# A change to a kernel

A Trainium2 kernel in raw Bass. Each change is traced through the code before it is run; then its result is given, and at the end why.

## The reference

~~~python
import numpy as np
import jax
import jax.numpy as jnp
def _softmax(x, axis=-1):
    return jax.nn.softmax(x, axis=axis)
def _gelu(x):
    return jax.nn.gelu(x, approximate=True)
def _silu(x):
    return jax.nn.silu(x)
def _sigmoid(x):
    return jax.nn.sigmoid(x)
def _layernorm(x, axis=-1, eps=1e-05):
    m = jnp.mean(x, axis=axis, keepdims=True)
    v = jnp.var(x, axis=axis, keepdims=True)
    return (x - m) / jnp.sqrt(v + eps)
def _scatter_add(tgt, idx, src, axis=0):
    return tgt.at[idx].add(src)
def _segment_sum(src, seg, n):
    return jax.ops.segment_sum(src, seg, n)
kernel_name = 'mk_adj_resnorm_d1_adj_r2_84101d'
def setup_inputs(seed: int=0):
    np.random.seed(seed)
    _w = jnp.asarray
    def _rec_inputs():
        import jax
        import jax.numpy as jnp
        _gk = jax.random.key(seed)
        x = -0.0005207 + 1.001 * jax.random.normal(jax.random.fold_in(_gk, 1), (4096, 128), jnp.float32)
        _a = jax.random.bernoulli(jax.random.fold_in(_gk, 2), 0.00195312, (4096, 4096))
        _a = jnp.logical_or(_a, jnp.swapaxes(_a, -1, -2))
        _a = jnp.logical_or(_a, jnp.eye(4096, dtype=bool))
        _af = _a.astype(jnp.float32)
        _af = _af * jax.random.uniform(jax.random.fold_in(_gk, 3), (4096, 4096), jnp.float32, 0.05, 5.41998)
        adj = _af
        return (x, adj)
    x, adj = _rec_inputs()
    def _L0_gnn_setup():
        import jax, jax.numpy as jnp
        import numpy as np
        N = 4096
        C = 128
        key = jax.random.key(seed)
        k1, k2, k3 = jax.random.split(key, 3)
        x = jax.random.normal(k1, (N, C), dtype=jnp.float32)
        evals = jax.random.uniform(k2, (N,), dtype=jnp.float32)
        evecs = jax.random.normal(k3, (N, N), dtype=jnp.float32)
        t = jnp.ones((1,), dtype=jnp.float32)
        return {'x': x, 'evals': evals, 'evecs': evecs, 't': t}
    _L0_gnn_all = _L0_gnn_setup()
    _L0_gnn_in = {k: v for k, v in _L0_gnn_all.items() if k in ('evals', 't')}
    del _L0_gnn_all
    return {'x': x, 'adj': adj, 'L0_gnn_evals': _L0_gnn_in['evals'], 'L0_gnn_t': _L0_gnn_in['t']}
def reference(x, adj, L0_gnn_evals, L0_gnn_t):
    import jax
    import jax.numpy as jnp
    def _L0_gnn_ref(x, evals, evecs, t):
        import jax, jax.numpy as jnp
        import numpy as np
        N = 4096
        C = 128
        t_eff = jnp.clip(t[0], 1e-08, None)
        x_spec = jnp.einsum('nk,nc->kc', evecs, x)
        coefs = jnp.exp(-evals * t_eff)[:, None]
        out = jnp.einsum('nk,kc->nc', evecs, coefs * x_spec)
        return out
    x = _layernorm(x + _L0_gnn_ref(x, L0_gnn_evals, adj, L0_gnn_t), axis=-1)
    return x
_drawn_inputs = setup_inputs
def setup_inputs(seed=0):
    import zlib
    import numpy as np
    out = dict(_drawn_inputs(seed))
    spreads = {}
    factors = {}
    for name, (base, spread) in spreads.items():
        noise = np.random.default_rng([zlib.crc32(name.encode()), seed]).standard_normal(out[name].shape)
        drawn = base * np.exp(spread * noise) if base else spread * noise
        out[name] = jnp.asarray(drawn.astype(out[name].dtype))
    for name, factor in factors.items():
        out[name] = (out[name] * factor).astype(out[name].dtype)
    return out
~~~

## The kernel

This version passes the check below. Lines that stand in the diff are not repeated here, as marked.

~~~python
from contextlib import ExitStack
import concourse.bass as bass
from concourse import mybir
F32 = mybir.dt.float32
F32R = mybir.dt.float32r
ACT = mybir.ActivationFunctionType
ALU = mybir.AluOpType
P = 128
SQ = 32
N = 4096
C = 128
KB = 512
JT = KB // P
PAIR = 2 * P
GROUP = 2 * PAIR
BLOCKS = N // KB
# ... lines 17 to 25 stand in the diff
        def sb(name, shape, dt=F32):
            return ctx.enter_context(nc.sbuf_tensor(name, shape, dt))
        def pb(name, shape):
            return ctx.enter_context(nc.psum_tensor(name, shape, F32))
        def sem(name):
            return ctx.enter_context(nc.semaphore(name))
        raw = sb("raw", [P, RAW, 2 * KB])
        a_hi = sb("a_hi", [P, 2, 2 * KB], F32R)
        a_lo = sb("a_lo", [P, 2, 2 * KB], F32R)
        x_hi = sb("x_hi", [P, N // P * C], F32R)
        x_lo = sb("x_lo", [P, N // P * C], F32R)
        at_hi = sb("at_hi", [P, JT, QUARTERS * GROUP], F32R)
        at_lo = sb("at_lo", [P, JT, QUARTERS * GROUP], F32R)
        b_raw = sb("b_raw", [P, 2, 2 * KB])
# ... lines 40 to 45 stand in the diff
        y_lo = sb("y_lo", [P, JT, C], F32R)
        outT = sb("outT", [P, N])
        ident = sb("ident", [P, P])
        coef = sb("coef", [P, N // P])
        t_col = sb("t_col", [P, 1])
        neg_t = sb("neg_t", [P, 1])
        stat6 = sb("stat6", [P, 4, 6])
        mean_var = sb("mean_var", [P, 2, 4, 2])
        var_eps = sb("var_eps", [P, 2, 4])
        std = sb("std", [P, 2, 4])
        rstd = sb("rstd", [P, 2, 4])
        shift = sb("shift", [P, 2, 4])
        ps_spec = pb("ps_spec", [P, KB])
        ps_y = pb("ps_y", [P, JT, C])
        ps_t = pb("ps_t", [P, 2, JT, PAIR])
        ps_out = pb("ps_out", [P, 2, GROUP])
        identity_zeroed = sem("identity_zeroed")
        identity_ready = sem("identity_ready")
        evals_loaded = sem("evals_loaded")
        t_loaded = sem("t_loaded")
# ... lines 66 to 72 stand in the diff
        hi_ready = sem("hi_ready")
        lo_v_ready = sem("lo_v_ready")
        lo_g_ready = sem("lo_g_ready")
        spec_done = sem("spec_done")
        turned = [sem(f"turned{k}") for k in range(2)]
# ... lines 78 to 86 stand in the diff
        y_hi_ready = sem("y_hi_ready")
        y_ready = sem("y_ready")
# ... lines 89 to 95 stand in the diff
        std_ready = sem("std_ready")
        rstd_ready = sem("rstd_ready")
        norm_ready = sem("norm_ready")
        normed = sem("normed")
        stored = sem("stored")
        adj_pairs = adj.rearrange("(r t p) k -> r p t k", t=2, p=P)
        adj_strips = adj.rearrange("(r s n) k -> r n s k", s=PAIR // SQ, n=SQ)
        x_quarters = x.rearrange("(g m p) c -> g p m c", g=QUARTERS, p=P)
        out_groups = out.rearrange("(g m p) c -> g p m c", m=GROUP // P, p=P)
        XQ = N // QUARTERS // P * C
        x_stage = [b_raw[:, 0], b_raw[:, 1],
                   b_sq[:, 0].rearrange("p j n -> p (j n)"), b_sq[:, 1].rearrange("p j n -> p (j n)")]
        def k_tiles(cols):
# ... lines 109 to 116 stand in the diff
                if unroll:
                    for q in range(QUARTERS - 1):
                        quarter(b, q, first, last, False)
                else:
                    with eng.Fori(0, QUARTERS - 1) as q:
                        quarter(b, q, first, last, False)
                quarter(b, QUARTERS - 1, first, last, True)
            one(0, True, False)
            with eng.Fori(1, BLOCKS - 1) as b:
                one(b, False, False)
            one(BLOCKS - 1, False, True)
        block = ctx.enter_context(nc.Block())
        @block.sync
        def _(sp):
            def load_pair(i, b, q):
# ... lines 132 to 143 stand in the diff
                        sp.wait_ge(b_turned, u * 2 + (i - 9))
                        load_strips(i, u // QUARTERS - 1, u % QUARTERS)
                    sp.wait_ge(lo_v_ready, u * 4 + (i - 3))
                    sp.wait_ge(lo_g_ready, u * 4 + (i - 3))
                    if i < 2:
                        sp.wait_ge(turned[i], u)
                    load_pair(i, u // QUARTERS, u % QUARTERS)
            def load_x(n):
                sp.dma_start(x_stage[n].rearrange("p (m c) -> p m c", c=C), x_quarters[n])\
                    .then_inc(x_loaded[n], 16)
            for i in range(RAW):
                load_pair(i, 0, 0)
                if i == 0:
                    load_x(0)
            load_x(1)
            load_quarter(1, strips=False)
            load_x(2)
# ... lines 161 to 167 stand in the diff
                if i < 2:
                    sp.wait_ge(turned[i], QUARTERS)
                sp.wait_ge(lo_v_ready, 4 * QUARTERS + i - 3)
                sp.wait_ge(lo_g_ready, 4 * QUARTERS + i - 3)
                load_pair(i, 1, 0)
# ... lines 173 to 204 stand in the diff
            def split_strips(b, q, k):
                act.wait_ge(b_turned, b * 8 + q * 2 + (k - 7))
                if k == 0:
                    act.wait_ge(group_added, b * GROUPS + q * 2)
                nc.scalar.activation(bt_hi[:, :, k * PAIR:(k + 1) * PAIR], b_sq[:, k], ACT.Copy)\
                    .then_inc(bt_hi_ready, 1)
# ... lines 211 to 218 stand in the diff
                    if i >= 2:
                        act.wait_ge(turned[i - 2], b * QUARTERS + q + 1)
                        if i == 2 and not first:
                            act.wait_ge(group_done, (b - 1) * GROUPS + q * 2 + 1)
                        nc.scalar.activation(at_hi[:, :, bass.ds(q * GROUP + (i - 2) * PAIR, PAIR)],
                                             ps_t[:, i - 2], ACT.Copy).then_inc(at_hi_ready, 1)
                    if end and i == 3:
                        act.wait_ge(spec_done, b * 16 + 16)
# ... lines 227 to 271 stand in the diff
                quarter(0, q, True, False, q == QUARTERS - 1)
            with pool.Fori(1, BLOCKS - 1) as b:
                with pool.Fori(0, QUARTERS) as q:
# ... lines 275 to 303 stand in the diff
                scale = coef[:, bass.ds((b - 1) * JT, JT)].unsqueeze(2).to_broadcast([P, JT, C])
                nc.vector.tensor_tensor(y_full, ps_y[:], scale, ALU.mult).then_inc(y_full_ready, 1)
            def split_y(b):
                dve.wait_ge(y_full_ready, b)
                nc.vector.tensor_copy(y_hi[:], y_full).then_inc(y_hi_ready, 1)
                dve.wait_ge(y_hi_ready, b)
                nc.vector.tensor_tensor(y_lo[:], y_full, y_hi[:].bitcast(F32), ALU.subtract).then_inc(y_ready, 1)
            def add_group(b, g, bank):
                dve.wait_ge(group_done, (b - 1) * GROUPS + g + 1)
                dve.wait_ge(group_added, b * GROUPS + g - (GROUPS - 1))
                sums = outT[:, bass.ds(g * GROUP, GROUP)]
                nc.vector.tensor_tensor(sums, sums, ps_out[:, bank], ALU.add).then_inc(group_added, 1)
            def turn_strips(b, q, k, begins=False):
# ... lines 317 to 324 stand in the diff
            def begin(b, first):
                if not first:
                    split_y(b)
# ... lines 328 to 340 stand in the diff
                        dve.wait_ge(at_hi_ready, b * 8 + q * 2 + (i - 1))
                        cols = bass.ds(q * GROUP + (i - 2) * PAIR, PAIR)
                        nc.vector.tensor_tensor(at_lo[:, :, cols], ps_t[:, i - 2], at_hi[:, :, cols].bitcast(F32),
                                                ALU.subtract).then_inc(at_lo_ready, 1)
                    if end and i == 3:
                        turn_strips(b, q + 1, 1, begins=first)
                        if not first:
                            add_group(b, q * 2 + 1, 1)
                        make_y(b + 1)
                        if not last:
                            low_ahead(i)
                        continue
                    if not (last and end and i >= 2):
                        low_ahead(i)
                    if first and i == 1 and not end:
                        round_x(q + 1)
                    if i >= 2 and not (first and not end):
                        turn_strips(b, q + 1, i - 2, begins=first)
                    if i == 3 and not first:
                        add_group(b, q * 2 + 1, 1)
            for q in range(QUARTERS):
                quarter(0, q, True, False, q == QUARTERS - 1)
            with dve.Fori(1, BLOCKS - 1) as b:
                begin(b, False)
                with dve.Fori(0, QUARTERS - 1) as q:
                    quarter(b, q, False, False, False)
                quarter(b, QUARTERS - 1, False, False, True)
            begin(BLOCKS - 1, False)
            with dve.Fori(0, QUARTERS - 1) as q:
# ... lines 370 to 383 stand in the diff
                for m in range(4):
                    s = nc.vector.bn_aggr(mean_var[:, g % 2, m, :], stat6[:, m, :])
                s.then_inc(mean_ready, 1)
            def row_var_eps(g):
                dve.wait_ge(mean_ready, g + 1)
                nc.vector.tensor_scalar_add(var_eps[:, g % 2], mean_var[:, g % 2, :, 1], EPS).then_inc(var_ready, 1)
            def row_rstd(g):
                dve.wait_ge(std_ready, g + 1)
                if g >= 2:
                    dve.wait_ge(normed, g - 1)
                nc.vector.reciprocal(rstd[:, g % 2], std[:, g % 2]).then_inc(rstd_ready, 1)
            def row_shift(g):
                dve.wait_ge(rstd_ready, g + 1)
# ... lines 397 to 419 stand in the diff
        def _(pe):
            pe.wait_ge(identity_ready, 1)
            def turn_pair(i):
                for n in range(2):
                    tile = k_tiles(raw[:, i, n * KB:(n + 1) * KB])
                    for j in range(JT):
                        last = nc.tensor.transpose(ps_t[:, i, j, n * P:(n + 1) * P], tile[:, j], ident[:])
                last.then_inc(turned[i], 1)
            def spectrum(b, q, i):
                count = b * 16 + q * 4 + (i + 1)
                if isinstance(b, int) and b == 0:
# ... lines 431 to 467 stand in the diff
            def turn_spectrum(b):
                pe.wait_ge(xspec_ready, b)
# ... lines 470 to 475 stand in the diff
            def begin(b, first):
                if not first:
                    turn_spectrum(b)
# ... lines 479 to 484 stand in the diff
                    if i >= 2 and not (last and end):
                        pe.wait_ge(raw_loaded[i - 2], (b * QUARTERS + q + 2) * 16)
                        pe.wait_ge(at_lo_ready, b * 8 + q * 2 + (i - 1))
# ... lines 488 to 506 stand in the diff
    import numpy as np
    import concourse.bacc as bacc
    from concourse.bass_utils import run_bass_kernel_spmd
    nc = bacc.Bacc("TRN2", target_bir_lowering=False, num_devices=1)
    arrays, args = {}, []
    for name in _INS:
        a = np.ascontiguousarray(inputs[name])
        arrays[f"in_{name}"] = a
        args.append(nc.dram_tensor(f"in_{name}", a.shape, mybir.dt.from_np(a.dtype), kind="ExternalInput").ap())
    result = nc.dram_tensor("out_0", (N, C), F32, kind="ExternalOutput").ap()
    build(nc, *args, result)
    return run_bass_kernel_spmd(nc, [arrays], core_ids=[0]).results[0]["out_0"]
~~~

## The check

Each version is built for the chip and then run in the instruction-level simulator with its race detector on. The run must end, and the outputs must be finite and agree with the reference within bounds. A version can fail by a data race, a semaphore race, a deadlock, NaN or inf, wrong values, a read of memory that it has not written, or a refusal by the build. The simulator fills memory that was never written with NaN and refuses most reads of bytes that still belong to an earlier tile. The race detector takes semaphore waits and drains, with what follows from them, as order. Queue order serves between TensorE's matmuls and transposes, except in the row-tile case below; on another engine it does not order a compute instruction's write after an earlier compute instruction's read, whatever the distance. It also counts as data races, when nothing orders them, two engines on one PSUM bank and 32-partition quadrant, reads included; two matmuls from different row tiles of one tiling mode into one bank and quadrant; and two Pool instructions in which different Q7 cores both read or both write the same 16 partitions, the cores being counted from each operand's start partition. A wait on an engine's compute instruction covers its earlier compute instructions. Most reads of SBUF or PSUM bytes last written under another tensor's name are refused, padding included.

## Change 1, to the kernel above

~~~diff
--- before.py
+++ after.py
@@ -17,9 +17,12 @@
 GROUPS = N // GROUP
 QUARTERS = GROUPS // 2
 RAW = 4
+ROW_SLOTS = 4
 V_COLS = 448
 EPS = 1e-5
 T_MIN = 1e-8
+ODD_AT = [2, 4, 6, 7]
+LAST_ORDER = [0, 2, 1, 4, 3, 6, 5, 7]
 def build(nc, x, adj, evals, t, out):
     ctx = ExitStack()
     with ctx:
@@ -40,6 +43,8 @@
         b_sq = sb("b_sq", [P, 2, JT, PAIR])
         bt_hi = sb("bt_hi", [P, JT, GROUP], F32R)
         bt_lo = sb("bt_lo", [P, JT, GROUP], F32R)
+        bt_hi_pairs = bt_hi[:].rearrange("p (i j) n -> p i (j n)", i=2)
+        bt_lo_pairs = bt_lo[:].rearrange("p (i j) n -> p i (j n)", i=2)
         xspec = sb("xspec", [P, KB])
         y_full = xspec[:].rearrange("p (j c) -> p j c", c=C)
         y_hi = sb("y_hi", [P, JT, C], F32R)
@@ -66,7 +71,7 @@
         neg_t_ready = sem("neg_t_ready")
         coef_ready = sem("coef_ready")
         x_loaded = [sem(f"x_loaded{n}") for n in range(QUARTERS)]
-        x_back = [sem(f"x_back{n}") for n in range(QUARTERS)]
+        x_turned = sem("x_turned")
         x_hi_ready = sem("x_hi_ready")
         x_lo_ready = sem("x_lo_ready")
         raw_loaded = [sem(f"raw_loaded{i}") for i in range(RAW)]
@@ -78,9 +83,10 @@
         at_hi_ready = sem("at_hi_ready")
         at_lo_ready = sem("at_lo_ready")
         b_loaded = [sem(f"b_loaded{k}") for k in range(2)]
+        c_loaded = [sem(f"c_loaded{k}") for k in range(2)]
         b_turned = sem("b_turned")
         bt_hi_ready = sem("bt_hi_ready")
-        bt_lo_ready = sem("bt_lo_ready")
+        bt_lo_ready = [sem(f"bt_lo_ready{k}") for k in range(2)]
         xspec_ready = sem("xspec_ready")
         xspec_turned = sem("xspec_turned")
         y_full_ready = sem("y_full_ready")
@@ -89,7 +95,6 @@
         group_done = sem("group_done")
         group_added = sem("group_added")
         rows_turned = sem("rows_turned")
-        rows_ready = sem("rows_ready")
         stats_ready = sem("stats_ready")
         mean_ready = sem("mean_ready")
         var_ready = sem("var_ready")
@@ -109,8 +114,19 @@
             return cols.rearrange("p (k j) -> p j k", j=JT)
         def final_bank(g):
             return ps_t[:, (g // 2) % 2, 2 * (g % 2):2 * (g % 2) + 2, :].rearrange("p j n -> p (j n)")
-        def rows(g):
-            return raw[:, g // 2, (g % 2) * GROUP:(g % 2 + 1) * GROUP]
+        def rows(s):
+            return raw[:, 2 + s // 2 % 2, (s % 2) * GROUP:(s % 2 + 1) * GROUP]
+        def a_slot(i, first):
+            i = i % 4 if first else i % 2
+            if i < 2:
+                return a_hi[:, i], a_lo[:, i]
+            return bt_hi_pairs[:, i - 2], bt_lo_pairs[:, i - 2]
+        def strips_slot(o, k):
+            return (raw if o % 2 else b_raw)[:, k]
+        def odd_parts(o):
+            if o % 2 == 0:
+                return bt_hi[:], bt_lo[:]
+            return tuple(m[:].rearrange("p i (j n) -> p (i j) n", n=GROUP) for m in (a_hi, a_lo))
         def over_blocks(eng, begin, quarter, unroll=False):
             def one(b, first, last):
                 begin(b, first)
@@ -132,12 +148,13 @@
                 sp.dma_start(raw[:, i].rearrange("p (t k) -> p t k", t=2),
                              adj_pairs[bass.ds(q * 4 + i, 1), :, :, bass.ds(b * KB, KB)]
                              .rearrange("r p t k -> p (r t) k")).then_inc(raw_loaded[i], 16)
-            def load_strips(k, b, q):
+            def load_strips(k, b, q, slot=None, loaded=b_loaded):
+                slot = b_raw[:, k] if slot is None else slot
                 strips = adj_strips[bass.ds(q * 4 + 2 + k, 1), :, :, bass.ds(b * KB, KB)]
                 for a in range(P // SQ):
                     src = strips[:, :, :, a * P:(a + 1) * P]
-                    sp.dma_start(b_raw[a * SQ:(a + 1) * SQ, k].rearrange("n (s c) -> n s c", c=P),
-                                 src.rearrange("r n s c -> n (r s) c")).then_inc(b_loaded[k], 16)
+                    sp.dma_start(slot[a * SQ:(a + 1) * SQ].rearrange("n (s c) -> n s c", c=P),
+                                 src.rearrange("r n s c -> n (r s) c")).then_inc(loaded[k], 16)
             def load_quarter(u, strips=True):
                 for i in range(RAW):
                     if i < 2 and strips:
@@ -161,7 +178,8 @@
             load_x(3)
             load_quarter(2, strips=False)
             load_quarter(3, strips=False)
-            sp.wait_ge(x_lo_ready, 2)
+            sp.wait_ge(x_lo_ready, QUARTERS // 2)
+            sp.wait_ge(x_turned, GROUPS // 2)
             for k in range(2):
                 load_strips(k, 0, 0)
             for i in range(RAW):
@@ -173,32 +191,31 @@
             with sp.Fori(QUARTERS + 1, BLOCKS * QUARTERS) as u:
                 load_quarter(u)
             last = BLOCKS * QUARTERS
-            for u in range(last, last + QUARTERS):
+            for o in range(QUARTERS):
                 for k in range(2):
-                    sp.wait_ge(b_turned, u * 2 + (k - 9))
-                    load_strips(k, BLOCKS - 1, u % QUARTERS)
-                if u == last:
-                    for n in range(QUARTERS):
-                        if n < 2:
-                            sp.wait_ge(turned[n], u)
-                        sp.wait_ge(lo_v_ready, u * 4 + (n - 3))
-                        sp.wait_ge(lo_g_ready, u * 4 + (n - 3))
-                        sp.dma_start(raw[:, n].rearrange("p (m c) -> p m c", c=C), x_quarters[n])\
-                            .then_inc(x_back[n], 16)
-            for g in range(GROUPS):
-                sp.wait_ge(normed, g + 1)
-                sp.dma_start(out_groups[g], rows(g).rearrange("p (m c) -> p m c", c=C)).then_inc(stored, 16)
+                    if o == 1:
+                        sp.wait_ge(lo_v_ready, last * 4 + (k - 3))
+                        sp.wait_ge(lo_g_ready, last * 4 + (k - 3))
+                        sp.wait_ge(turned[k], last)
+                    else:
+                        before = last + o - (1 if o == 0 else 2)
+                        sp.wait_ge(b_turned, (before - QUARTERS) * 2 + k + 1)
+                    load_strips(k, BLOCKS - 1, o, strips_slot(o, k), c_loaded if o % 2 else b_loaded)
+            for s in range(GROUPS):
+                sp.wait_ge(normed, s + 1)
+                sp.dma_start(out_groups[LAST_ORDER[s]], rows(s).rearrange("p (m c) -> p m c", c=C))\
+                    .then_inc(stored, 16)
             sp.wait_ge(stored, 16 * GROUPS)
         @block.scalar
         def _(act):
             act.dma_start(coef[:].rearrange("p (b j) -> p b j", j=JT),
                           evals.rearrange("(b p j) -> p b j", p=P, j=JT)).then_inc(evals_loaded, 16)
             act.dma_start(t_col[:], t.rearrange("(a b) -> a b", a=1).to_broadcast([P, 1])).then_inc(t_loaded, 16)
-            def round_pair(i):
-                nc.scalar.activation(a_hi[:, i % 2], raw[:, i % RAW], ACT.Copy).then_inc(hi_ready, 1)
+            def round_pair(i, first):
+                nc.scalar.activation(a_slot(i, first)[0], raw[:, i % RAW], ACT.Copy).then_inc(hi_ready, 1)
             for i in range(2):
                 act.wait_ge(raw_loaded[i], 16)
-                round_pair(i)
+                round_pair(i, True)
             act.wait_ge(evals_loaded, 16)
             act.wait_ge(neg_t_ready, 1)
             nc.scalar.activation(coef[:], coef[:], ACT.Exp, scale=neg_t[:]).then_inc(coef_ready, 1)
@@ -211,8 +228,11 @@
             def quarter(b, q, first, last, end):
                 def round_ahead(i):
                     act.wait_ge(raw_loaded[(i + 2) % RAW], (b * QUARTERS + q + (i + 2) // RAW + 1) * 16)
-                    act.wait_ge(spec_done, b * 16 + q * 4 + (i + 1))
-                    round_pair(i + 2)
+                    if not first:
+                        act.wait_ge(spec_done, b * 16 + q * 4 + (i + 1))
+                    elif q * 4 + i >= 2:
+                        act.wait_ge(spec_done, q * 4 + i - 1)
+                    round_pair(i + 2, first)
                 for i in range(4):
                     if i < 2 and not first:
                         split_strips(b, q, i)
@@ -227,45 +247,70 @@
                         nc.scalar.activation(xspec[:], ps_spec[:], ACT.Copy).then_inc(xspec_ready, 1)
                     if not (last and end and i >= 2):
                         round_ahead(i)
-            over_blocks(act, lambda b, first: None, quarter)
-            for g in range(GROUPS + 2):
-                if g % 2 == 0 and g < GROUPS:
-                    for k in range(2):
-                        split_strips(BLOCKS, g // 2, k)
-                if g < 2:
-                    continue
-                n = g - 2
-                act.wait_ge(var_ready, n + 1)
-                nc.scalar.activation(std[:, n % 2], var_eps[:, n % 2], ACT.Sqrt).then_inc(std_ready, 1)
-                act.wait_ge(norm_ready, n + 1)
+                    if first and i < 2:
+                        g = 2 * q + i
+                        act.wait_ge(x_turned, g + 1)
+                        nc.scalar.activation(outT[:, g * GROUP:(g + 1) * GROUP], ps_out[:, i], ACT.Copy)\
+                            .then_inc(group_added, 1)
+            for q in range(QUARTERS):
+                quarter(0, q, True, False, q == QUARTERS - 1)
+            with act.Fori(1, BLOCKS - 1) as b:
+                with act.Fori(0, QUARTERS - 1) as q:
+                    quarter(b, q, False, False, False)
+                quarter(b, QUARTERS - 1, False, False, True)
+            with act.Fori(0, QUARTERS - 1) as q:
+                quarter(BLOCKS - 1, q, False, True, False)
+            quarter(BLOCKS - 1, QUARTERS - 1, False, True, True)
+            def odd_hi(o):
+                if o == 0:
+                    act.wait_ge(group_done, (BLOCKS - 1) * GROUPS)
+                elif o >= 2:
+                    act.wait_ge(group_done, (BLOCKS - 1) * GROUPS + ODD_AT[o - 2] + 1)
+                for k in range(2):
+                    act.wait_ge(b_turned, (BLOCKS - 1) * 8 + o * 2 + k + 1)
+                    nc.scalar.activation(odd_parts(o)[0][:, :, k * PAIR:(k + 1) * PAIR], b_sq[:, k], ACT.Copy)\
+                        .then_inc(bt_hi_ready, 1)
+            def normalise(s):
+                act.wait_ge(norm_ready, s + 1)
+                if s >= ROW_SLOTS:
+                    act.wait_ge(stored, 16 * (s - ROW_SLOTS + 1))
                 for m in range(4):
-                    row = nc.scalar.activation(rows(n)[:, m * C:(m + 1) * C], rows(n)[:, m * C:(m + 1) * C],
-                                               ACT.Identity, bias=shift[:, n % 2, m:m + 1],
-                                               scale=rstd[:, n % 2, m:m + 1])
+                    row = nc.scalar.activation(rows(s)[:, m * C:(m + 1) * C], final_bank(s)[:, m * C:(m + 1) * C],
+                                               ACT.Identity, bias=shift[:, s % 2, m:m + 1],
+                                               scale=rstd[:, s % 2, m:m + 1])
                 row.then_inc(normed, 1)
+            odd_hi(0)
+            odd_hi(1)
+            for s in range(GROUPS):
+                act.wait_ge(var_ready, s + 1)
+                nc.scalar.activation(std[:, s % 2], var_eps[:, s % 2], ACT.Sqrt).then_inc(std_ready, 1)
+                normalise(s)
+                if s in (1, 3):
+                    odd_hi(2 + s // 2)
         @block.gpsimd
         def _(pool):
             nc.gpsimd.memset(ident[:], 0.0).then_inc(identity_zeroed, 1)
             pool.wait_ge(identity_zeroed, 1)
             nc.gpsimd.affine_select(out=ident[:], in_=ident[:], compare_op=ALU.not_equal, fill=1.0, base=0,
                                     pattern=[[-1, P]], channel_multiplier=1).then_inc(identity_ready, 1)
-            def low_part(i):
-                nc.gpsimd.tensor_tensor(a_lo[:, i % 2, V_COLS:], raw[:, i % RAW, V_COLS:],
-                                        a_hi[:, i % 2, V_COLS:].bitcast(F32), ALU.subtract).then_inc(lo_g_ready, 1)
+            def low_part(i, first):
+                hi, lo = a_slot(i, first)
+                nc.gpsimd.tensor_tensor(lo[:, V_COLS:], raw[:, i % RAW, V_COLS:], hi[:, V_COLS:].bitcast(F32),
+                                        ALU.subtract).then_inc(lo_g_ready, 1)
             def low_x(n):
                 pool.wait_ge(x_hi_ready, n + 1)
                 cols = slice(n * XQ, (n + 1) * XQ)
                 nc.gpsimd.tensor_tensor(x_lo[:, cols], x_stage[n], x_hi[:, cols].bitcast(F32), ALU.subtract)\
                     .then_inc(x_lo_ready, 1)
             pool.wait_ge(hi_ready, 1)
-            low_part(0)
+            low_part(0, True)
             low_x(0)
             pool.wait_ge(hi_ready, 2)
-            low_part(1)
+            low_part(1, True)
             def quarter(b, q, first, last, end):
                 for i in range(2 if last and end else 4):
                     pool.wait_ge(hi_ready, b * 16 + q * 4 + (i + 3))
-                    low_part(i + 2)
+                    low_part(i + 2, first)
                     if first and i == 1 and not end:
                         low_x(q + 1)
             for q in range(QUARTERS):
@@ -275,29 +320,27 @@
                     quarter(b, q, False, False, False)
             for q in range(QUARTERS):
                 quarter(BLOCKS - 1, q, False, True, q == QUARTERS - 1)
-            for q in range(QUARTERS):
-                for k in range(2):
-                    pool.wait_ge(bt_hi_ready, BLOCKS * 8 + q * 2 + (k - 7))
-                    cols = slice(k * PAIR, (k + 1) * PAIR)
-                    nc.gpsimd.tensor_tensor(bt_lo[:, :, cols], b_sq[:, k], bt_hi[:, :, cols].bitcast(F32),
-                                            ALU.subtract).then_inc(bt_lo_ready, 1)
+            for o in range(QUARTERS):
+                pool.wait_ge(bt_hi_ready, (BLOCKS - 1) * 8 + o * 2 + 1)
+                hi, lo = odd_parts(o)
+                nc.gpsimd.tensor_tensor(lo[:, :, :PAIR], b_sq[:, 0], hi[:, :, :PAIR].bitcast(F32),
+                                        ALU.subtract).then_inc(bt_lo_ready[0], 1)
         @block.vector
         def _(dve):
-            def low_part(i):
-                nc.vector.tensor_tensor(a_lo[:, i % 2, :V_COLS], raw[:, i % RAW, :V_COLS],
-                                        a_hi[:, i % 2, :V_COLS].bitcast(F32), ALU.subtract).then_inc(lo_v_ready, 1)
+            def low_part(i, first):
+                hi, lo = a_slot(i, first)
+                nc.vector.tensor_tensor(lo[:, :V_COLS], raw[:, i % RAW, :V_COLS], hi[:, :V_COLS].bitcast(F32),
+                                        ALU.subtract).then_inc(lo_v_ready, 1)
             def round_x(n):
                 dve.wait_ge(x_loaded[n], 16)
                 nc.vector.tensor_copy(x_hi[:, n * XQ:(n + 1) * XQ], x_stage[n]).then_inc(x_hi_ready, 1)
-            for g in range(GROUPS):
-                nc.vector.memset(outT[:, g * GROUP:(g + 1) * GROUP], 0.0).then_inc(group_added, 1)
             dve.wait_ge(t_loaded, 16)
             nc.vector.tensor_scalar(neg_t[:], t_col[:], T_MIN, -1.0, ALU.max, ALU.mult).then_inc(neg_t_ready, 1)
             round_x(0)
             dve.wait_ge(hi_ready, 1)
-            low_part(0)
+            low_part(0, True)
             dve.wait_ge(hi_ready, 2)
-            low_part(1)
+            low_part(1, True)
             dve.wait_ge(coef_ready, 1)
             def make_y(b):
                 dve.wait_ge(xspec_turned, b)
@@ -317,8 +360,9 @@
                 dve.wait_ge(b_loaded[k], (b * 4 + q - 3) * (16 * P // SQ))
                 if begins:
                     dve.wait_ge(x_lo_ready, QUARTERS)
+                    dve.wait_ge(x_turned, GROUPS)
                 else:
-                    dve.wait_ge(bt_lo_ready, b * 8 + q * 2 + (k - 9))
+                    dve.wait_ge(bt_lo_ready[k], b * 4 + q - 4)
                 nc.vector.transpose(b_sq[:, k].rearrange("p j (s n) -> p s j n", n=SQ),
                                     b_raw[:, k].rearrange("p (s n j) -> p s j n", j=JT, n=SQ))\
                     .then_inc(b_turned, 1)
@@ -328,13 +372,13 @@
             def quarter(b, q, first, last, end):
                 def low_ahead(i):
                     dve.wait_ge(hi_ready, b * 16 + q * 4 + (i + 3))
-                    low_part(i + 2)
+                    low_part(i + 2, first)
                 for i in range(4):
                     if i < 2 and not first:
                         dve.wait_ge(bt_hi_ready, b * 8 + q * 2 + (i - 7))
                         cols = slice(i * PAIR, (i + 1) * PAIR)
                         nc.vector.tensor_tensor(bt_lo[:, :, cols], b_sq[:, i], bt_hi[:, :, cols].bitcast(F32),
-                                                ALU.subtract).then_inc(bt_lo_ready, 1)
+                                                ALU.subtract).then_inc(bt_lo_ready[i], 1)
                     if i == 2 and not first:
                         add_group(b, q * 2, 0)
                     if i >= 2:
@@ -370,14 +414,31 @@
                 quarter(BLOCKS - 1, q, False, True, False)
             quarter(BLOCKS - 1, QUARTERS - 1, False, True, True)
             split_y(BLOCKS)
-            def add_residual(g):
+            def turn_odd(o):
+                for k in range(2):
+                    dve.wait_ge((c_loaded if o % 2 else b_loaded)[k],
+                                (o // 2 + 1 if o % 2 else (BLOCKS - 1) * 4 + o // 2 + 1) * (16 * P // SQ))
+                    dve.wait_ge(bt_lo_ready[k], (BLOCKS - 1) * 4 + o)
+                    nc.vector.transpose(b_sq[:, k].rearrange("p j (s n) -> p s j n", n=SQ),
+                                        strips_slot(o, k).rearrange("p (s n j) -> p s j n", j=JT, n=SQ))\
+                        .then_inc(b_turned, 1)
+            def odd_lo(o):
+                dve.wait_ge(bt_hi_ready, (BLOCKS - 1) * 8 + o * 2 + 2)
+                hi, lo = odd_parts(o)
+                nc.vector.tensor_tensor(lo[:, :, PAIR:], b_sq[:, 1], hi[:, :, PAIR:].bitcast(F32),
+                                        ALU.subtract).then_inc(bt_lo_ready[1], 1)
+            def add_last(s):
+                dve.wait_ge(group_done, (BLOCKS - 1) * GROUPS + s + 1)
+                dve.wait_ge(group_added, BLOCKS * GROUPS)
+                g = LAST_ORDER[s]
+                sums = outT[:, g * GROUP:(g + 1) * GROUP]
+                nc.vector.tensor_tensor(sums, sums, ps_out[:, s % 2], ALU.add).then_inc(group_added, 1)
+            def row_stats(g):
                 dve.wait_ge(rows_turned, g + 1)
-                dve.wait_ge(x_back[g // 2], 16)
-                nc.vector.tensor_tensor(rows(g), rows(g), final_bank(g), ALU.add).then_inc(rows_ready, 1)
-            def row_stats(g):
-                dve.wait_ge(rows_ready, g + 1)
+                if g >= 1:
+                    dve.wait_ge(mean_ready, g)
                 for m in range(4):
-                    s = nc.vector.bn_stats(stat6[:, m, :], rows(g)[:, m * C:(m + 1) * C])
+                    s = nc.vector.bn_stats(stat6[:, m, :], final_bank(g)[:, m * C:(m + 1) * C])
                 s.then_inc(stats_ready, 1)
             def row_mean_var(g):
                 dve.wait_ge(stats_ready, g + 1)
@@ -397,23 +458,24 @@
                 nc.vector.scalar_tensor_tensor(out=shift[:, g % 2], in0=mean_var[:, g % 2, :, 0], scalar=-1.0,
                                                in1=rstd[:, g % 2], op0=ALU.mult, op1=ALU.mult)\
                     .then_inc(norm_ready, 1)
-            for g in range(GROUPS + 1):
-                if g >= 1:
-                    add_residual(g - 1)
-                if g < GROUPS:
-                    add_group(BLOCKS, g, g % 2)
-                if g >= 1:
-                    row_stats(g - 1)
-                if g >= 2:
-                    row_rstd(g - 2)
-                if g >= 1:
-                    row_mean_var(g - 1)
-                if g >= 2:
-                    row_shift(g - 2)
-                if g >= 1:
-                    row_var_eps(g - 1)
-                if g < GROUPS - 2:
-                    turn_strips(BLOCKS, g // 2 + 1, g % 2)
+            odd_lo(0)
+            for s in range(GROUPS + 1):
+                if s < GROUPS:
+                    add_last(s)
+                if s >= 1:
+                    row_stats(s - 1)
+                if s >= 2:
+                    row_rstd(s - 2)
+                if s >= 1:
+                    row_mean_var(s - 1)
+                if s >= 2:
+                    row_shift(s - 2)
+                if s >= 1:
+                    row_var_eps(s - 1)
+                if s in (0, 2, 4):
+                    turn_odd(s // 2 + 1)
+                if s in (1, 3, 5):
+                    odd_lo(s // 2 + 1)
             row_rstd(GROUPS - 1)
             row_shift(GROUPS - 1)
         @block.tensor
@@ -431,37 +493,40 @@
                     pe.wait_ge(x_lo_ready, q + 1)
                 pe.wait_ge(lo_v_ready, count)
                 pe.wait_ge(lo_g_ready, count)
+                hi, lo = a_slot(i, isinstance(b, int) and b == 0)
                 for n in range(2):
                     tile = slice((q * 8 + i * 2 + n) * P, (q * 8 + i * 2 + n + 1) * P)
                     cols = slice(n * KB, (n + 1) * KB)
                     opens = q == 0 and i == 0 and n == 0
                     closes = q == QUARTERS - 1 and i == 3 and n == 1
-                    nc.tensor.matmul(ps_spec[:], x_hi[:, tile], a_hi[:, i % 2, cols], start=opens, stop=False)
-                    nc.tensor.matmul(ps_spec[:], x_hi[:, tile], a_lo[:, i % 2, cols], start=False, stop=False)
-                    last = nc.tensor.matmul(ps_spec[:], x_lo[:, tile], a_hi[:, i % 2, cols], start=False,
-                                            stop=closes)
+                    nc.tensor.matmul(ps_spec[:], x_hi[:, tile], hi[:, cols], start=opens, stop=False)
+                    nc.tensor.matmul(ps_spec[:], x_hi[:, tile], lo[:, cols], start=False, stop=False)
+                    last = nc.tensor.matmul(ps_spec[:], x_lo[:, tile], hi[:, cols], start=False, stop=closes)
                 last.then_inc(spec_done, 1)
-            def synthesis_half(b, q, h):
+            def synthesis_half(b, q, h, step=None):
                 odd, half = h // 2, h % 2
+                step = q * 2 + odd if step is None else step
+                bank = step % 2
                 if half == 0:
-                    pe.wait_ge(group_added, b * GROUPS + q * 2 + odd - 1)
+                    pe.wait_ge(group_added, b * GROUPS + step - 1)
                     pe.wait_ge(y_hi_ready, b)
                     if odd:
-                        pe.wait_ge(bt_lo_ready, b * 8 + q * 2 - 6)
+                        for k in range(2):
+                            pe.wait_ge(bt_lo_ready[k], b * 4 + q - 3)
                     else:
                         pe.wait_ge(at_lo_ready, b * 8 + q * 2 - 6)
                 if odd:
-                    hi, lo = bt_hi[:], bt_lo[:]
+                    hi, lo = odd_parts(q if isinstance(b, int) and b == BLOCKS else 0)
                 else:
                     hi, lo = (m[:, :, q * GROUP:(q + 1) * GROUP] for m in (at_hi, at_lo))
                 js = range(2 * half, 2 * half + 2)
                 for j in js:
-                    nc.tensor.matmul(ps_out[:, odd], y_hi[:, j], hi[:, j], start=j == 0, stop=False)
-                    nc.tensor.matmul(ps_out[:, odd], y_hi[:, j], lo[:, j], start=False, stop=False)
+                    nc.tensor.matmul(ps_out[:, bank], y_hi[:, j], hi[:, j], start=j == 0, stop=False)
+                    nc.tensor.matmul(ps_out[:, bank], y_hi[:, j], lo[:, j], start=False, stop=False)
                 if half == 0:
                     pe.wait_ge(y_ready, b)
                 for j in js:
-                    product = nc.tensor.matmul(ps_out[:, odd], y_lo[:, j], hi[:, j], start=False,
+                    product = nc.tensor.matmul(ps_out[:, bank], y_lo[:, j], hi[:, j], start=False,
                                                stop=j == JT - 1)
                 if half == 1:
                     product.then_inc(group_done, 1)
@@ -470,6 +535,15 @@
                 for j in range(JT):
                     last = nc.tensor.transpose(ps_y[:, j], k_tiles(xspec[:])[:, j], ident[:])
                 last.then_inc(xspec_turned, 1)
+            def turn_x(n):
+                if n:
+                    pe.wait_ge(group_added, 2 * n)
+                for k in range(2):
+                    for m in range(4):
+                        lo = (k * 4 + m) * C
+                        last = nc.tensor.transpose(ps_out[:, k, m * P:(m + 1) * P], x_stage[n][:, lo:lo + C],
+                                                   ident[:])
+                    last.then_inc(x_turned, 1)
             for i in range(2):
                 pe.wait_ge(raw_loaded[i], 16)
                 turn_pair(i)
@@ -479,6 +553,9 @@
             def quarter(b, q, first, last, end):
                 for i in range(4):
                     spectrum(b, q, i)
+                    if first and i == 0:
+                        pe.wait_ge(x_loaded[q], 16)
+                        turn_x(q)
                     if not first:
                         for h in ([i] if q or i > 1 else [[], [0, 1]][i]):
                             synthesis_half(b, q, h)
@@ -488,19 +565,20 @@
                         turn_pair(i - 2)
             over_blocks(pe, begin, quarter, unroll=True)
             turn_spectrum(BLOCKS)
-            def turn_rows(g):
-                pe.wait_ge(group_added, BLOCKS * GROUPS + g + 1)
-                if g >= 4:
-                    pe.wait_ge(rows_ready, g - 3)
+            def turn_rows(s):
+                pe.wait_ge(group_added, BLOCKS * GROUPS + s + 1)
+                if s >= 4:
+                    pe.wait_ge(normed, s - 3)
                 for m in range(4):
-                    lo = g * GROUP + m * P
-                    last = nc.tensor.transpose(final_bank(g)[:, m * P:(m + 1) * P], outT[:, lo:lo + P], ident[:])
+                    lo = LAST_ORDER[s] * GROUP + m * P
+                    last = nc.tensor.transpose(final_bank(s)[:, m * P:(m + 1) * P], outT[:, lo:lo + P], ident[:])
                 last.then_inc(rows_turned, 1)
-            for g in range(GROUPS):
+            for s in range(GROUPS):
+                g = LAST_ORDER[s]
                 for half in range(2):
-                    synthesis_half(BLOCKS, g // 2, 2 * (g % 2) + half)
-                if g >= 1:
-                    turn_rows(g - 1)
+                    synthesis_half(BLOCKS, g // 2, 2 * (g % 2) + half, step=s)
+                if s >= 1:
+                    turn_rows(s - 1)
             turn_rows(GROUPS - 1)
 _INS = ["x", "adj", "L0_gnn_evals", "L0_gnn_t"]
 def kernel(**inputs):
~~~

### Trace

1. The diff in order.
- Constants: ROW_SLOTS, ODD_AT, LAST_ORDER.
- bt_hi and bt_lo gain [P,2,1024] views. x_back and rows_ready go; x_turned and c_loaded[2] come; bt_lo_ready becomes two semaphores.
- rows(s) uses raw slots 2 and 3. a_slot, strips_slot and odd_parts choose buffers.
- SP: waits on x_turned, new tail strip loads, stores in LAST_ORDER.
- ACT: four rounding slots in block 0, x copied from ps_out to outT, odd_hi, normalise out of PSUM with a wait on stored.
- Pool: tail low parts for k=0 only.
- DVE: the outT memsets go; turn_odd, odd_lo, add_last; row_stats reads final_bank.
- PE: turn_x, a step argument, reordered tail.

2. Shapes. `bt_hi[:].rearrange("p (i j) n -> p i (j n)", i=2)` turns [128,4,512] into [128,2,1024], which matches a_hi. The reverse view of a_hi with n=512 gives [128,4,512]. final_bank is 2*256 fp32, 2 KiB, one bank. Both views keep the tensor's own name. These fit.

3. Do the four rounding slots of block 0 overrun a reader? Pair n = q*4+i+2 goes to slot n%4, last used by pair n-4; the wait `spec_done, q*4 + i - 1` equals n-3, which is that pair's completion. Pair 2 (q=0, i=0) needs none. Pair 9 (q=1, i=3) waits for 6, so pair 5 is done. Pair 17 (q=3, i=3) goes to slot 1 and waits for 14, so pair 13 is done. Block 1 reads slots 0 and 1, as a_slot(i, False) says. Before block 1's split_strips writes bt_hi, ACT has met `spec_done, b * 16 + 16` = 16, which covers pairs 14 and 15 and, through lo_g_ready and lo_v_ready, their low parts. Closed.

4. The memsets are gone: who writes outT before the first add? PE's turn_x(q) waits x_loaded[q], fills both ps_out banks and raises x_turned twice; ACT copies bank i to group 2q+i and increments group_added. turn_x(1) waits group_added 2, so both banks were drained. By the end of q=3 the count is 8, as the memsets gave. Synthesis (1,0) waits only for group_added 7, so can DVE's add mix with ACT's eighth increment? ACT's copy g=7 precedes its xspec activation; xspec_ready leads to turn_spectrum, xspec_turned, make_y, y_hi_ready and then synthesis. The chain orders all eight first.

5. x_stage reuse. b_raw holds x0 and x1; SP now waits x_lo_ready 2 and x_turned 4 before load_strips. b_sq holds x2 and x3; turn_strips with begins waits x_lo_ready 4 and x_turned 8. The readers DVE, Pool and PE are all covered.

6. bt_lo_ready split. After quarter(b,q) each member holds (b-1)*4+q+1. turn_strips(b,q+1,k) asks b*4+q-3, the same number; synthesis asks the same for both k. In the tail [0] passes from DVE to Pool at 29. Pool waits bt_hi_ready 57, whose ACT instruction waited group_done 56, behind which PE waited for 28. The two writers are ordered.

7. Tail loads. o=0 waits b_turned 55+k, the turning of strip set 27. o=1 goes to raw[0], raw[1] after lo_v_ready and lo_g_ready 125+k and turned 32. o=2 waits 57+k, o=3 waits 59+k. turn_odd asks b_loaded 30*64 at o=2 and c_loaded 64 and 128 at o=1 and 3; each reload follows the turning of the previous contents. Counts agree.

8. Can the tail deadlock? s=0: add_last(0) needs group_done 57, an even group; turn_odd(1) needs bt_lo_ready 29, supplied by Pool and by odd_lo(0). s=3: odd_lo(2) waits bt_hi_ready 62, from odd_hi(2), after normalise(1), which needs row_shift(1), earlier in the same trip. s=5: odd_lo(3) waits 64, from odd_hi(3), after normalise(3) and row_shift(3), again earlier in the trip. ODD_AT 2,4,6,7 are the places of 1,3,5,7 in LAST_ORDER, so odd_hi(2) waits 59 and odd_hi(3) waits 61 correctly. No cycle.

9. Small DVE buffers and final banks. row_stats waits mean_ready before rewriting stat6. mean_var[g%2] is rewritten after row_rstd(g-1) has met std_ready g; ACT issues that Sqrt after its norm_ready g-1 wait, so row_shift(g-2) is finished. PE reuses a final bank after normed s-3; DVE's statistics reach ACT through norm_ready before ACT reads the same bank. These are ordered.

10. Rows now have four places, so normalise(4) overwrites the slot of s=0. Which line frees it? `act.wait_ge(stored, 16 * (s - ROW_SLOTS + 1))` asks 16 at s=4, 32 at s=5, 64 at s=7. The stores: `sp.wait_ge(normed, s + 1)` then a dma_start with `.then_inc(stored, 16)`. Between two stores SP waits only on normed, never on stored.

11. Does stored >= 16 mean that store 0 has landed? When ACT reaches s=4 it has issued normalise(0) to (3), so normed can be 4 and stores 0 to 3 can all be in flight, each adding 16 to the same semaphore. The Trainium skill's DMA page states that DMA completion is not FIFO per issuing engine, and that two DMAs in flight sharing one semaphore let a wait pass before the earlier has fully landed; it calls for one semaphore per in-flight slot. So 16 can come from store 1, or from parts of several stores.

12. Could another path order stores 0 and 1? Store 1 needs normed 2, an ACT event that does not depend on store 0. No engine other than ACT waits on stored before the final `stored, 16 * GROUPS`. At s=5 the wait of 32 has the same trouble. The old code waited on stored only at the full total, where which DMA came first did not matter. Every other reloaded slot here has its own semaphore (raw_loaded[i], x_loaded[n], b_loaded[k], c_loaded[k]). Nothing closes the question.

13. Weighing. Steps 2 to 9 close. Steps 10 to 12 leave an intermediate wait on a semaphore that several unordered DMAs raise, and with it ACT's write to raw[2] beside store 0's read. The wait itself is the primary defect, present in the program on every schedule; the overwritten row is its consequence. The forecast is a semaphore race on stored at normalise(4). The remaining doubt is whether the checker treats stores from one SP queue as finishing in order.

Verdict before the run: it fails with a semaphore race (chance of passing: 17 in 100).

### Result

The version failed with a semaphore race.

~~~text
SemaphoreRace: Activation (I-681) waits for semaphore $148 stored >= 16, which can be met by SP (I-290) (incremented it to 16) and also by SP (I-296) (incremented it to 64): on hardware the wait may pass after either.
~~~

## Trying a fix

Steps 10 to 12 found this fault. ACT's wait for `stored >= 16` is that of `normalise(4)`. I-290 fits store 0; I-296, at 64, is likely store 3, the last that may be in flight. Each of the four row places needs its own semaphore.

~~~diff
--- before.py
+++ after.py
@@ -103,5 +103,5 @@
         norm_ready = sem("norm_ready")
         normed = sem("normed")
-        stored = sem("stored")
+        stored = [sem(f"stored{k}") for k in range(ROW_SLOTS)]
         adj_pairs = adj.rearrange("(r t p) k -> r p t k", t=2, p=P)
         adj_strips = adj.rearrange("(r s n) k -> r n s k", s=PAIR // SQ, n=SQ)
@@ -205,6 +205,7 @@
                 sp.wait_ge(normed, s + 1)
                 sp.dma_start(out_groups[LAST_ORDER[s]], rows(s).rearrange("p (m c) -> p m c", c=C))\
-                    .then_inc(stored, 16)
-            sp.wait_ge(stored, 16 * GROUPS)
+                    .then_inc(stored[s % ROW_SLOTS], 16)
+            for k in range(ROW_SLOTS):
+                sp.wait_ge(stored[k], 16 * (GROUPS // ROW_SLOTS))
         @block.scalar
         def _(act):
@@ -274,5 +275,5 @@
                 act.wait_ge(norm_ready, s + 1)
                 if s >= ROW_SLOTS:
-                    act.wait_ge(stored, 16 * (s - ROW_SLOTS + 1))
+                    act.wait_ge(stored[s % ROW_SLOTS], 16 * (s // ROW_SLOTS))
                 for m in range(4):
                     row = nc.scalar.activation(rows(s)[:, m * C:(m + 1) * C], final_bank(s)[:, m * C:(m + 1) * C],
~~~

`rows(s)` repeats every four steps, so `s % ROW_SLOTS` names the place. At s=4 to 7 ACT waits for 16 on that place's semaphore, which only its first store can supply: the second store waits for `normed`, raised after that wait. SP ends with 32 on each of four, all eight stores. Three more semaphores are needed; the message numbers `stored` 148, below 256. The remaining risk is a fault elsewhere in the reordered tail that this one hid. Chance of passing: 85 in 100.

The patched version passed the check.

The run confirms the forecast: with a semaphore for each row place the version passes, and no second fault showed. The patched version was not run on a chip. The patch cures the fault and gives up nothing of the change: four stores may still be in flight, at the price of three more semaphores. SP could instead wait for `stored` to reach 16 * s before store s, which would keep one semaphore but serialise the stores; that was not run.

## Why change 1 failed

The deciding rule is that of the Trainium skill's DMA page: completion is not FIFO per issuing engine, so a count that several stores in flight can raise does not say which of them has landed. The page's remedy is one semaphore per in-flight slot. Before the change each of the eight row groups had a place of its own in `raw`, and `stored` was awaited only at its full total. On a chip ACT may overwrite a row slot while its store still reads it, giving wrong output rows (not run).

The trace in hindsight. The forecast was right. Steps 10 and 11 decided it, and step 12 checked that nothing else orders the stores.

Recounted: seven blocks of four quarters give each `bt_lo_ready` member 28, and one more gives 29; odd set 2 ends at `bt_hi_ready` 62 and set 3 at 64; 16 * (7 - 4 + 1) = 64 at s=7.

Step 13's doubt, whether the checker takes stores of one SP queue as finishing in order, is settled for this wait: it does not take their increments of one semaphore as landing in order. The patched version shares all the other lines of change 1 and passed, so the check found no fault in what steps 2 to 9 closed.

To carry over. When a wait on a DMA semaphore asks for less than the full total, check that every DMA on that semaphore which the wait does not count is ordered after the wait, or after the completions that the wait counts. If one is ordered after neither, add that order or give each in-flight slot its own semaphore.
